# A change to a kernel

A Trainium2 kernel in raw Bass. Each change is traced through the code before it is run; then its result is given, and at the end why.

## The inputs

From the reference program:

~~~python
kernel_name = 'mk_early_fusion_d1_tok_img512_r4_1567cb'
~~~

The reference program's inputs, by name, type and shape:

~~~text
x: float32 [64, 3, 224, 224]
txt: float32 [64, 32, 128]
L0_tok_conv_w: float32 [768, 128]
L0_tok_conv_b: float32 [128]
L0_tok_cls_token: float32 [1, 1, 128]
L0_tok_pos_embed: float32 [1, 197, 128]
L0_tok_ln1_w: float32 [4, 128]
L0_tok_ln1_b: float32 [4, 128]
L0_tok_qkv_w: float32 [4, 128, 384]
L0_tok_qkv_b: float32 [4, 384]
L0_tok_proj_w: float32 [4, 128, 128]
L0_tok_proj_b: float32 [4, 128]
L0_tok_ln2_w: float32 [4, 128]
L0_tok_ln2_b: float32 [4, 128]
L0_tok_fc1_w: float32 [4, 128, 256]
L0_tok_fc1_b: float32 [4, 256]
L0_tok_fc2_w: float32 [4, 256, 128]
L0_tok_fc2_b: float32 [4, 128]
L0_tok_norm_w: float32 [128]
L0_tok_norm_b: float32 [128]
L0_attn_conv_w: float32 [128, 1, 4]
L0_attn_conv_b: float32 [128]
L0_attn_q_w: float32 [128, 128]
L0_attn_mem_w1: float32 [128, 128]
L0_attn_mem_w2: float32 [128, 128]
L0_attn_eta_w1: float32 [128, 128]
L0_attn_eta_w2: float32 [128, 128]
L0_attn_alpha_w1: float32 [128, 128]
L0_attn_alpha_w2: float32 [128, 128]
L0_ffn_gate_w: float32 [128, 16]
L0_ffn_w1: float32 [16, 128, 512]
L0_ffn_b1: float32 [16, 512]
L0_ffn_w2: float32 [16, 512, 128]
L0_ffn_b2: float32 [16, 128]
L0_ffn_sw1: float32 [128, 512]
L0_ffn_sb1: float32 [512]
L0_ffn_sw2: float32 [512, 128]
L0_ffn_sb2: float32 [128]
~~~

## The kernel

This version passes the check below. Parts that the changes do not touch are left out, as marked.

~~~python
from contextlib import ExitStack
import concourse.bass as bass
from concourse import mybir
F32 = mybir.dt.float32
BF16 = mybir.dt.bfloat16
I32 = mybir.dt.int32
U32 = mybir.dt.uint32
ALU = mybir.AluOpType
ACT = mybir.ActivationFunctionType
AX = mybir.AxisListType
B, D, HEADS, HD = 64, 128, 8, 16
DEPTH, HID = 4, 256
NTOK = 197
TC = 99
TB = 2 * TC
PAIRS = B // 2
PW = 2 * TB
KC = 3 * 16 * 16 // 128
TXT = 32
L = NTOK + TXT
T = B * L
EPS = 1e-5
# ... lines 23 to 25 left out
def wait(eng, sem, value):
    if isinstance(value, int) and value <= 0:
        return
    eng.wait_ge(sem, value)
# ... lines 30 to 55 left out
class Sems:
    def __init__(self, nc, ctx, names):
        self.nc, self.all = nc, {}
        for n in names.split():
            self.all[n] = ctx.enter_context(nc.semaphore(n))
    def __getitem__(self, name):
        return self.all[name]
    def clear(self):
        nums = sorted(s.num for s in self.all.values())
        first = nums[0]
        for a, b in zip(nums, nums[1:] + [None]):
            if b != a + 1:
                self.nc.gpsimd.sem_clear(range(first, a + 1))
                first = b
        self.nc.all_engine_barrier()
# ... lines 71 to 88 left out
TURNED_PART, MAXED_PART = 1, 2
NORM_AT = (1, 6, 11, 16, 21, 26)
NORMED = len(NORM_AT)
def layers_phase(nc, g, A):
    with ExitStack() as ctx:
# ... lines 94 to 100 left out
        def sb(name, shape, dt=F32):
            return ctx.enter_context(nc.sbuf_tensor("a_" + name, shape, dt))
# ... lines 103 to 106 left out
        stats, mv, ve, rstd = sb("stats", [TC, 4, 6]), sb("mv", [TC, 4, 2]), sb("ve", [TC, 4]), sb("rstd", [TC, 4])
# ... lines 108 to 117 left out
        ident = sb("ident", [TC, TC], BF16)
        rec = sb("rec", [TC, 16])
        shared = sb("shared", [128, 3 * 2 * KC * TB + KC * D + 4 * D + 2 * PW])
        def places(shapes, at=0):
# ... lines 122 to 140 left out
        e_ve, e_rstd, e_shift = (sb(f"e_{n}", [TC, 4, 1]) for n in ("ve", "rstd", "shift"))
        S = ctx.enter_context(nc.psum_tensor("a_S", [128, 2, 512], F32))
        St = ctx.enter_context(nc.psum_tensor("a_St", [128, 2, 512], F32))
        O, M0, M1, M2 = (ctx.enter_context(nc.psum_tensor(n, [128, 512], F32)) for n in ("a_O", "a_M0", "a_M1", "a_M2"))
# ... lines 145 to 209 left out
        with nc.Block() as block:
# ... lines 211 to 567 left out
            def _(pool):
# ... lines 569 to 638 left out
                def norm(n, part):
# ... lines 640 to 647 left out
                    if part == 5:
                        wait(pool, s["e_xw"], n + 1)
                        rows = g.h[0:TC, 4 * n:4 * n + 4, :]
# ... lines 651 to 654 left out
            def _(dve):
# ... lines 656 to 704 left out
                def attn(l, i, p, even, live, y):
                    nxt, then, last = live(1), live(2), live(-1)
                    def bn(t0):
# ... lines 708 to 795 left out
                def norm(n, part):
# ... lines 797 to 813 left out
                    if part == 5:
                        wait(dve, s["e_xn"], n + 1)
                        wait(dve, s["e_norm"], 16)
                        rows = g.h[0:TC, 4 * n:4 * n + 4, :]
# ... lines 818 to 821 left out
def vit(nc, g, A, ctx):
    g.ident = ctx.enter_context(nc.sbuf_tensor("ident", [128, 128], F32))
    g.neg_half = ctx.enter_context(nc.sbuf_tensor("neg_half", [128, 1], F32))
    g.eps = ctx.enter_context(nc.sbuf_tensor("eps", [128, 1], F32))
    g.h = ctx.enter_context(nc.sbuf_tensor("h", [128, 2 * B, D], F32))
    g.all_mean = ctx.enter_context(nc.sbuf_tensor("all_mean", [128, 128], F32))
# ... lines 828 to 830 left out
def lay_out(np, x, p):
    f = {k: np.asarray(v) for k, v in p.items()}
    xp = np.asarray(x).reshape(B, 3, 14, 16, 14, 16).transpose(0, 1, 3, 5, 2, 4).reshape(B, KC, 128, 196)
    X = np.zeros((B, 128, KC, TB), np.float32)
# ... lines 835 to 839 left out
    rows = np.concatenate([f["cls_token"].reshape(1, D), np.repeat(f["conv_b"][None], NTOK - 1, 0)])
# ... lines 841 to 843 left out
    return {
# ... lines 845 to 850 left out
        "norm": np.repeat(np.stack([f["norm_w"], f["norm_b"]])[None], TC, 0),
        "ident": np.eye(128, dtype=np.float32),
    }
TL = 115
WL = 2 * L
# ... lines 856 to 874 stand in the diff
        gel, arg = ([[sb(f"{n}{p}{k}", [D, WL]) for k in range(2)] for p in range(2)] for n in ("gel", "arg"))
        Tp, Cp = (ctx.enter_context(nc.psum_tensor(n, [128, 512], F32)) for n in ("f_T", "f_C"))
        Up, Zp = ([ctx.enter_context(nc.psum_tensor(f"f_{n}{k}", [128, 512], F32)) for k in range(2)] for n in "UZ")
        txt_in, sent = ([s[f"f_{n}{p}"] for p in range(4)] for n in ("txt", "out"))
        rows = [TC, TC - 1, TC, TC - 1, 2 * TXT]
        def live(n):
            return 0 <= n < PAIRS
        def normed(n, t):
            return g.h[0:TC, 4 * n + t, :] if n < NORMED and t < 4 else y[n % 4][:, t, :]
        def xc(n):
            return g.xT[:, n * WL:(n + 1) * WL]
        with nc.Block() as block:
            @block.sync
            def _(sp):
                for dst, src, sem in ((taps, "taps", "f_taps"), (gate_w, "gate_w", "f_gate_w")):
# ... lines 890 to 893 left out
                for i in range(-LAST, PAIRS):
# ... lines 895 to 900 left out
                    if live(n):
                        wait(sp, s["f_y"], n + 1 - NORMED)
                        for t in range(4):
                            row = n * WL + (t // 2) * L + (t % 2) * TC
                            sp.dma_start(g.hcat[row:row + rows[t], :],
                                         normed(n, t)[0:rows[t]]).then_inc(sent[n % 4], 16)
                for p in range(4):
                    sp.wait_ge(sent[p], 16 * PAIRS)
                sp.wait_ge(s["f_txt"], 16)
            @block.tensor
            def _(pe):
                def down(n):
                    for k in range(2):
                        wait(pe, s["f_gelu"], 2 * n + k + 1)
                        wait(pe, s["f_arg"], 2 * n - 1 + k)
                        nc.tensor.matmul(Zp[k][:, 0:WL], gate_w[:, 2 * k + 1, :], gel[n % 2][k][:],
# ... lines 917 to 947 stand in the diff
                        down(i - 2)
                    if live(i + 1):
                        conv(i + 1)
# ... lines 951 to 955 left out
            def _(act):
                def gelu(n):
                    for k in range(2):
                        wait(act, s["f_up"], 2 * n + k + 1)
                        wait(act, s["f_down"], 2 * n - 3 + k)
                        nc.scalar.activation(gel[n % 2][k][:], Up[k][:, 0:WL], ACT.Gelu).then_inc(s["f_gelu"], 1)
                def normalise(n):
                    wait(act, s["f_shift"], n + 1 - NORMED)
                    wait(act, s["f_z"], n - 3)
                    wait(act, sent[n % 4], 64 * (n // 4))
                    for t in range(4):
# ... lines 967 to 1001 stand in the diff
                    for k in range(2):
                        wait(pool, s["f_tanh"], 2 * n + k + 1)
                        wait(pool, s["f_sum"], 2 * n - 1 + k)
# ... lines 1005 to 1019 stand in the diff
                                            norm[:, 1, :].unsqueeze(1).to_broadcast([TC, 4, D]),
# ... lines 1021 to 1058 stand in the diff
                    wait(dve, s["f_y"], n + 1 - NORMED)
                    wait(dve, txt_in[n % 4], 16 * (n // 4 + 1))
                    wait(dve, s["f_aggr2"], n)
                    for t in range(5):
                        bn = nc.vector.bn_stats(stats2[:, t, :], normed(n, t))
# ... lines 1064 to 1095 stand in the diff
                    nc.vector.tensor_tensor(arg[n % 2][k][:], Zp[k][:, 0:WL], xc(n), ALU.add).then_inc(s["f_arg"], 1)
                for p in range(4):
                    nc.vector.memset(y[p][:, 4, :], 0.0).then_inc(s["f_set"], 1)
                for p in range(2):
# ... lines 1100 to 1131 stand in the diff
        s = Sems(nc, ctx, "g_sum g_set g_mean g_scan g_pair")
        def sb(name, shape, dt=F32):
            return ctx.enter_context(nc.sbuf_tensor("g_" + name, shape, dt))
        mean, zero, one_step = sb("mean", [128, 2, L]), sb("zero", [128, L]), sb("one", [128, 2, L])
# ... lines 1136 to 1169 left out
def memory_phase(nc, g, A):
    with ExitStack() as ctx:
        s = Sems(nc, ctx, "y_load y_set y_xc y_q y_sq y_max y_rinv y_qn y_qT y_q2 y_up y_gelu y_g2 y_down y_hc0 y_hc1 "
                 "y_pre y_h2 y_stats y_aggr y_ve y_rstd y_zn y_zout0 y_zout1 y_turned y_zs y_zst y_logit y_lg")
        def sb(name, shape, dt=F32):
            return ctx.enter_context(nc.sbuf_tensor("y_" + name, shape, dt))
        w = sb("w", [D, 3, D])
        router = sb("router", [D, 16])
        xc = [sb(f"xc{p}", [D, WL + 1]) for p in range(2)]
        junk, ss, rinv = sb("junk", [TL, 4, D]), sb("ss", [TL, 4]), sb("rinv", [TL, 4])
# ... lines 1180 to 1185 left out
        stats, mv, ve, rstd = sb("stats", [TL, 4, 6]), sb("mv", [TL, 4, 2]), sb("ve", [TL, 4]), sb("rstd", [TL, 4])
# ... lines 1187 to 1193 left out
        rows = [TL, TL - 1, TL, TL - 1]
        cols = [(t // 2) * L + (t % 2) * TL for t in range(4)]
        with nc.Block() as block:
# ... lines 1197 to 1320 left out
            def _(dve):
# ... lines 1322 to 1326 left out
                def body(i, p, live):
# ... lines 1328 to 1334 left out
                    if live(1):
# ... lines 1336 to 1341 left out
                        for t in range(4):
                            bn = nc.vector.bn_stats(stats[:, t, :], g.h[0:TL, bass.ds((i + 1) * 4 + t, 1), :]
# ... lines 1344 to 1347 left out
                        for t in range(4):
                            bn = nc.vector.bn_aggr(mv[:, t, :], stats[:, t, :])
# ... lines 1350 to 1375 left out
                run_pairs(dve, body, 3)
        s.clear()
E = 16
CAP = T // E
# ... lines 1380 to 1386 stand in the diff
GROUPS = [[0], [1], [2, 3], [4, 5, 6, 7], [8, 9, 10, 11, 12, 13, 14, 15]]
XROWS, XCOLS = [120, 112, 112, 114], [0, 120, 232, 344]
XL = 120
SLOTS = WL + XCOLS[3] + XL
# ... lines 1391 to 1401 stand in the diff
                 "bounds hot found local inside placed token turned copied y done0 done1 "
                 + " ".join(f"x{e}{m}" for e in range(E) for m in range(2)))
        W = T // 8
        def sb(name, shape, dt=F32):
            return ctx.enter_context(nc.sbuf_tensor("z_" + name, shape, dt))
        sw1, sw2, sb1 = sb("sw1", [D, EH]), sb("sw2", [128, 4, D]), sb("sb1", [128, 4])
        sb2 = sb("sb2", [TL, D])
# ... lines 1409 to 1414 left out
        run64 = prob_run[0:B, :].bitcast(BF16).rearrange("p (e n) -> p e n", n=RUN)
        runx = sb("runx", [128, 8, RUN], BF16)
        wide = sb("wide", [128, 2 * W])
        gt, tie = wide[:, 0:W], wide[:, W:2 * W]
        first, last = sb("first", [B, E]), sb("last", [B, E])
        by_eighth = wide[0:TL, 0:2 * B * E].rearrange("p (c q k e) -> p c q k e", c=2, q=8, k=8)
        run = sb("run", [128, W])
# ... lines 1422 to 1428 stand in the diff
        old = g.h[:].rearrange("p t d -> p (t d)")
        def reuse(pair, pairs, parts=128):
            return old[0:parts, pair * 512:(pair + pairs) * 512]
        tokens_of = [old] * 9 + [g.xT[:]] * (E - 9)
        x = [tokens_of[e][0:XL, (e % 9) * 8 * ROW:(e % 9 + 1) * 8 * ROW].rearrange("p (k n) -> p k n", n=ROW)
             for e in range(E)]
        ew1 = [reuse(21 + p, 1) for p in range(2)]
# ... lines 1436 to 1438 left out
        eb2 = g.xT[0:XL, 18 * WL:18 * WL + E * D].rearrange("p (e d) -> p e d", d=D)
        U = [ctx.enter_context(nc.psum_tensor(f"z_U{n}", [128, 512], F32)) for n in range(4)]
        O = [ctx.enter_context(nc.psum_tensor(f"z_O{p}", [128, 512], F32)) for p in range(2)]
        X, C = (ctx.enter_context(nc.psum_tensor(n, [128, 512], F32)) for n in ("z_X", "z_C"))
        fail = X[:, 0:1].bitcast(I32)
        summed, sent = [s["sum0"], s["sum1"]], [s["sent0"], s["sent1"]]
        ew, done = [s["ew0"], s["ew1"]], [s["done0"], s["done1"]]
# ... lines 1446 to 1456 left out
        def expert_of(n):
            return n - FIRST_EXPERT if 0 <= n - FIRST_EXPERT < E else None
        with nc.Block() as block:
            @block.sync
# ... lines 1461 to 1467 stand in the diff
                for c in range(2):
                    n = TL - c
                    sp.dma_start(g.table[:, D:ROW].rearrange("(b l) e -> l b e", l=L)[c * TL:c * TL + n],
                                 g.logits[0:n, c]).then_inc(s["table"], 16)
                sp.wait_ge(s["t_final"], 3)
                def write(n):
                    for e in GROUPS[n]:
                        sp.dma_start(g.counts[e].rearrange("(k b) n -> k (b n)", k=8),
                                     runx[e::E].rearrange("p b n -> p (b n)")).then_inc(save[n], 16)
# ... lines 1477 to 1499 left out
            def _(pe):
                def up(n, parts=range(4)):
                    u = n - PAIRS
                    if u >= 0:
                        wait(pe, ew[u // 2 % 2], 32 * (u // 4 + 1))
                        wait(pe, s["copied"], u + 1)
                    for k in parts:
                        wait(pe, s["gelu"], 4 * (n - 1) + k + 1)
                        if u < 0:
                            w, m = sw1, g.xT[:, n * WL:(n + 1) * WL]
                        else:
                            w, m = ew1[u // 2 % 2], eT[u % 2][:, 0:WL]
                        nc.tensor.matmul(U[k][:, 0:WL], w[:, k * 128:(k + 1) * 128], m, start=True,
                                         stop=True).then_inc(s["up"], 1)
                def down(n, tiles=range(4)):
                    u = n - PAIRS
                    w = sw2 if u < 0 else ew2[u // 2 % 2]
                    rows, cols = (TL, COLS) if u < 0 else (XL, XCOLS)
                    wait(pe, summed[n % 2], n // 2)
                    wait(pe, s["gelu"], 4 * (n + 1))
                    for t in tiles:
                        to = O[n % 2][0:rows, t * D:(t + 1) * D]
# ... lines 1522 to 1535 left out
                def turn_prob(k):
                    wait(pe, s["r_prob"], 2)
                    for q in (2 * k, 2 * k + 1):
                        for c in range(2):
                            n, at = TL - c, q % 2 * L + c * TL
                            mm = nc.tensor.transpose((X, C, O[0], O[1])[k][:, at:at + n],
                                                     by_eighth[0:n, c, q].rearrange("p k e -> p (k e)"),
                                                     g.ident[0:n, 0:n])
                    mm.then_inc(s["r_turn"], 1)
                def count(k):
                    wait(pe, s["t_count"], k + 1)
                    wait(pe, s["t_step"], k)
# ... lines 1548 to 1567 stand in the diff
                up(0)
                turned = found = 0
                for n in range(PAIRS + UNITS):
# ... lines 1571 to 1579 left out
                    if len(bits) == 2:
                        up(n + 1, range(2))
                        count(bits[0])
                        up(n + 1, range(2, 4))
                        down(n, range(1))
                        count(bits[1])
# ... lines 1586 to 1600 stand in the diff
                    down(n, range(2))
                    if n == LAST_BIT + 1:
                        pe.wait_ge(s["t_step"], BITS)
                        pe.wait_ge(s["t_pref"], 1)
                        nc.tensor.matmul(C[:, 0:1], same[:], n_gt[:], start=True, stop=False)
                        nc.tensor.matmul(C[:, 0:1], ahead[:], run[:, W - 1:W], start=False, stop=True).then_inc(s["t_off"], 1)
                    if n == LAST_BIT + 2:
# ... lines 1608 to 1617 stand in the diff
                    u = n - PAIRS
                    for k in range(4):
                        wait(act, s["up"], 4 * n + k + 1)
                        wait(act, s["down"], n - 1)
                        bias = sb1[:, k:k + 1] if u < 0 else eb1[:, u // 2, k:k + 1]
                        nc.scalar.activation(gel[n % 2][:, k, 0:WL], U[k][:, 0:WL], ACT.Gelu_apprx_tanh,
                                             bias=bias).then_inc(s["gelu"], 1)
                def copy_x(u):
                    wait(act, s["turned"], u + 1)
                    wait(act, s["up"], 4 * (PAIRS + u - 1))
# ... lines 1628 to 1630 left out
                def send(n):
                    p = n % 2
                    act.wait_ge(summed[p], n // 2 + 1)
                    rows = out[n * WL:(n + 1) * WL, :].rearrange("(b l) d -> l b d", b=2)
# ... lines 1635 to 1652 left out
            def _(pool):
                def gather(e, rounds=range(4)):
                    if e < 9:
                        wait_summed(pool, ((e + 1) * 8 * ROW - 1) // 512)
                    else:
                        wait(pool, s["up"], 4 * (((e - 8) * 8 * ROW - 1) // WL + 1))
                    for r in rounds:
                        wait(pool, s["token"], 4 * e + r + 1)
                        for t in range(2):
                            k = 2 * r + t
                            n = XL
                            nc.gpsimd.indirect_dma_start(
                                out=x[e][0:n, k, :], out_offset=None, in_=g.table[:, :],
                                in_offset=bass.IndirectOffsetOnAxis(g.token[0:n, e, k:k + 1].bitcast(U32), 0))\
                                .then_inc(x_in[e][r // 2], 16)
# ... lines 1668 to 1684 left out
                pool.wait_ge(s["load"], 112)
                for n in range(PAIRS):
                    wait_summed(pool, n // 2 - 1)
                    h2 = g.h[0:TL, 4 * n:4 * n + 4, :]
                    nc.gpsimd.tensor_tensor(h2, h2, sb2[:].unsqueeze(1).to_broadcast([TL, 4, D]),
                                            ALU.add).then_inc(s["bias"], 1)
                pool.wait_ge(s["table"], 32)
                for e in range(AHEAD):
                    gather(e)
                for p in range(2):
# ... lines 1695 to 1702 stand in the diff
            def _(dve):
                def total_of(n):
                    u = n - PAIRS
                    p = n % 2
                    wait(dve, s["down"], n + 1)
                    if u < 0:
                        wait(dve, sent[p], 32 * (n // 2))
                        wait(dve, s["bias"], n + 1)
                        nc.vector.tensor_tensor(ys[p][:], O[p][0:TL, :].rearrange("p (t d) -> p t d", t=4),
                                                g.h[0:TL, 4 * n:4 * n + 4, :], ALU.add).then_inc(summed[p], 1)
# ... lines 1713 to 1773 left out
                    nc.vector.tensor_copy(runx[:, :, BLK], before[:]).then_inc(s["t_final"], 1)
                    dve.wait_ge(s["t_final"], 2)
                    nc.vector.tensor_tensor(runx[:, :, BLK + 2], before[:], runx[:, :, BLK], ALU.subtract).then_inc(s["t_final"], 1)
                def one_hot(e):
                    n = group[e]
                    es = GROUPS[n]
                    if e == es[0]:
                        dve.wait_ge(back[n], 16 * len(es))
                        at = slice(es[0], es[-1] + 1)
                        nc.vector.tensor_tensor(first[:, at], run64[:, at, BLK], run64[:, at, BLK + 2],
                                                ALU.add).then_inc(s["bounds"], 1)
                        dve.wait_ge(s["bounds"], 2 * n + 1)
                        nc.vector.tensor_tensor(last[:, at], first[:, at], run64[:, at, BLK - 1],
                                                ALU.add).then_inc(s["bounds"], 1)
                        dve.wait_ge(s["bounds"], 2 * n + 2)
                    nc.vector.tensor_scalar(hot[e % 2], order[:], first[:, e:e + 1], None,
                                            ALU.is_ge).then_inc(s["hot"], 1)
                    dve.wait_ge(s["hot"], 2 * e + 1)
# ... lines 1792 to 1811 stand in the diff
                nc.vector.memset(zero[:], 0.0).then_inc(s["t_set"], 1)
                def wide_b(a):
                    return a.unsqueeze(2).to_broadcast([TL, B, E])
                for c in range(2):
                    lg = g.logits[:, c]
                    nc.vector.tensor_reduce(mx[:, c, :], lg, AX.X, ALU.max).then_inc(s["r_max"], 1)
                    dve.wait_ge(s["r_max"], c + 1)
                    nc.vector.tensor_tensor(lg, lg, wide_b(mx[:, c, :]), ALU.subtract).then_inc(s["r_sub"], 1)
# ... lines 1820 to 1837 left out
                for n in range(PAIRS + UNITS):
                    bits, e = bits_of(n), expert_of(n)
                    for k in bits:
                        settle(k)
                        if k + 1 < BITS:
                            search(k + 1)
                        else:
# ... lines 1845 to 1864 stand in the diff
def constants(np):
    p = np.arange(128)
    same = (p[:, None] % E == p[None, :] % E).astype(np.float32)
    first = np.array([m * WL + c for m in range(2) for c in XCOLS])
    return {
# ... lines 1870 to 1876 stand in the diff
    return {
        "txt": np.asarray(txt).reshape(B * TXT, D),
        "taps": np.ascontiguousarray(np.concatenate([a["conv_w"][:, 0, :], a["conv_b"][:, None]], 1)),
        "gate_w": np.ascontiguousarray(np.stack([a["eta_w1"], a["eta_w2"], a["alpha_w1"], a["alpha_w2"]], 1)),
# ... lines 1881 to 1888 left out
def build(nc, A, out):
    with ExitStack() as ctx:
        g = Core()
        vit(nc, g, A, ctx)
        g.xT = ctx.enter_context(nc.sbuf_tensor("xT", [D, T], F32))
        g.logits = ctx.enter_context(nc.sbuf_tensor("logits", [TL, 2, B, E], F32))
        g.token = ctx.enter_context(nc.sbuf_tensor("token", [XL, E, 8], I32))
# ... lines 1896 to 1907 left out
def kernel(x, txt, **params):
# ... lines 1909 to 1911 left out
    def part(prefix):
# ... lines 1913 to 1916 left out
    A = {k: nc.dram_tensor(f"in_{k}", v.shape, mybir.dt.from_np(v.dtype), kind="ExternalInput").ap()
# ... lines 1918 to 1922 left out
~~~

## The check

Each version is built for the chip and then run in the instruction-level simulator with its race detector on. The run must end, and the outputs must be finite and agree with the reference within bounds. A version can fail by a data race, a semaphore race, a deadlock, NaN or inf, wrong values, a read of memory that it has not written, or a refusal by the build. The simulator fills memory that was never written with NaN and refuses most reads of bytes that still belong to an earlier tile.

## Change 1, to the kernel above

~~~diff
--- before.py
+++ after.py
@@ -856,19 +856,18 @@
 def fuse_phase(nc, g, A):
     LAST = 7
     with ExitStack() as ctx:
-        s = Sems(nc, ctx, "f_taps f_gate_w f_txt f_set f_diag f_centred "
+        s = Sems(nc, ctx, "f_taps f_gate_w f_txt f_set f_diag "
                  + " ".join(f"f_txt{p} f_out{p}" for p in range(4)) +
-                 " f_stats f_aggr f_ve f_rstd f_shift f_xn f_xw f_y f_stats2 f_aggr2 f_ve2 f_rstd2 "
-                 "f_z f_turned f_zT f_conv f_xc f_up f_gelu f_down f_arg f_tanh f_sum")
+                 " f_stats f_aggr f_ve f_rstd f_shift f_xn f_xw f_y f_stats2 f_aggr2 f_ve2 f_rstd2 f_shift2 "
+                 "f_z f_turned f_zT f_first f_conv f_xc f_up f_gelu f_down f_arg f_tanh f_sum")
         def sb(name, shape, dt=F32):
             return ctx.enter_context(nc.sbuf_tensor("f_" + name, shape, dt))
         taps, gate_w, norm = sb("taps", [D, 5]), sb("gate_w", [D, 4, D]), g.norm
-        centre, tap_diag, diag = sb("centre", [D, D]), sb("tap_diag", [D, 4, D]), sb("diag", [D, 4, D])
+        diag = sb("diag", [D, 3, D])
         stats, stats2 = sb("stats", [TC, 4, 6]), sb("stats2", [TC, 5, 6])
-        mv, ve, rstd, shift = ([sb(f"{n}{p}", [TC, 4, w]) for p in range(2)]
-                               for n, w in (("mv", 2), ("ve", 1), ("rstd", 1), ("shift", 1)))
-        mv2, ve2 = sb("mv2", [TC, 5, 2]), sb("ve2", [TC, 5, 1])
-        rstd2 = [sb(f"rstd2{p}", [TC, 5, 1]) for p in range(2)]
+        mv, mv2 = sb("mv", [TC, 4, 2]), sb("mv2", [TC, 5, 2])
+        ve, nm, rstd, shift = ([sb(f"{n}{p}", [TC, 4, 1]) for p in range(2)] for n in ("ve", "nm", "rstd", "shift"))
+        ve2, nm2, rstd2, shift2 = ([sb(f"{n}2{p}", [TC, 5, 1]) for p in range(2)] for n in ("ve", "nm", "rstd", "shift"))
         y = [sb(f"y{p}", [TC, 5, D]) for p in range(4)]
         z = [sb(f"z{p}", [TC, 5, D]) for p in range(2)]
         zT = [sb(f"zT{p}", [D, 2, L + 3]) for p in range(2)]
@@ -917,31 +916,31 @@
                                          start=True, stop=True).then_inc(s["f_down"], 1)
                 def conv(n):
                     if n == 0:
-                        pe.wait_ge(s["f_diag"], 6)
+                        pe.wait_ge(s["f_diag"], 3)
                     wait(pe, s["f_zT"], n + 1)
                     wait(pe, s["f_xc"], n)
-                    for k in range(4):
+                    for k in range(3):
                         mm = nc.tensor.matmul(Cp[:, 0:WL].rearrange("p (b l) -> p b l", b=2), diag[:, k, :],
-                                              zT[n % 2][:, :, k:k + L], start=(k == 0), stop=(k == 3))
+                                              zT[n % 2][:, :, k:k + L], start=(k == 0), stop=(k == 2))
                     mm.then_inc(s["f_conv"], 1)
                 def turn(n):
                     wait(pe, s["f_z"], n + 1)
                     wait(pe, s["f_zT"], n)
+                    wait(pe, s["f_first"], n)
                     for t in range(4):
-                        at = (t // 2) * NTOK + (t % 2) * TC
+                        at = (t // 2) * L + (t % 2) * TC
                         nc.tensor.transpose(Tp[:, at:at + rows[t]], z[n % 2][0:rows[t], t, :],
                                             g.ident[0:rows[t], 0:rows[t]])
-                    nc.tensor.transpose(Tp[:, 2 * NTOK:WL], z[n % 2][0:rows[4], 4, :],
-                                        g.ident[0:rows[4], 0:rows[4]]).then_inc(s["f_turned"], 1)
+                    for b in range(2):
+                        of = slice(b * TXT, (b + 1) * TXT)
+                        mm = nc.tensor.transpose(Tp[:, b * L + NTOK:(b + 1) * L], z[n % 2][of, 4, :], g.ident[of, of])
+                    mm.then_inc(s["f_turned"], 1)
                 def up(n):
                     wait(pe, s["f_xc"], n + 1)
                     for k in range(2):
                         wait(pe, s["f_gelu"], 2 * n - 1 + k)
                         nc.tensor.matmul(Up[k][:, 0:WL], gate_w[:, 2 * k, :], xc(n),
                                          start=True, stop=True).then_inc(s["f_up"], 1)
-                pe.wait_ge(s["f_diag"], 5)
-                nc.tensor.matmul(Cp[:], centre[:], tap_diag[:].rearrange("p k d -> p (k d)"),
-                                 start=True, stop=True).then_inc(s["f_centred"], 1)
                 pe.wait_ge(s["f_gate_w"], 16)
                 for i in range(-LAST, PAIRS + 3):
                     if live(i - 2):
@@ -967,35 +966,35 @@
                         a = nc.scalar.activation(y[n % 4][:, t, :], g.h[0:TC, 4 * n + t, :], ACT.Identity,
                                                  bias=shift[n % 2][:, t, :], scale=rstd[n % 2][:, t, :])
                     a.then_inc(s["f_xn"], 1)
-                def conv_out(n):
-                    wait(act, s["f_conv"], n + 1)
-                    nc.scalar.activation(xc(n), Cp[:, 0:WL], ACT.Identity, bias=taps[:, 4:5]).then_inc(s["f_xc"], 1)
+                def normalise_again(n):
+                    wait(act, s["f_shift2"], n + 1)
+                    wait(act, s["f_turned"], n - 1)
+                    for t in range(5):
+                        a = nc.scalar.activation(z[n % 2][:, t, :], normed(n, t), ACT.Identity,
+                                                 bias=shift2[n % 2][:, t, :], scale=rstd2[n % 2][:, t, :])
+                    a.then_inc(s["f_z"], 1)
                 def turned_out(n):
                     wait(act, s["f_turned"], n + 1)
                     wait(act, s["f_conv"], n - 1)
-                    nc.scalar.activation(zT[n % 2][:, :, 3:3 + NTOK],
-                                         Tp[:, 0:2 * NTOK].rearrange("p (b l) -> p b l", b=2), ACT.Copy)
-                    nc.scalar.activation(zT[n % 2][:, :, 3 + NTOK:],
-                                         Tp[:, 2 * NTOK:WL].rearrange("p (b l) -> p b l", b=2),
+                    nc.scalar.activation(zT[n % 2][:, :, 3:], Tp[:, 0:WL].rearrange("p (b l) -> p b l", b=2),
                                          ACT.Copy).then_inc(s["f_zT"], 1)
                 def tanh(n):
                     for k in range(2):
                         wait(act, s["f_arg"], 2 * n + k + 1)
                         nc.scalar.activation(arg[n % 2][k][:], arg[n % 2][k][:], ACT.Tanh,
                                              scale=0.5).then_inc(s["f_tanh"], 1)
-                act.wait_ge(s["f_taps"], 16)
                 act.wait_ge(s["f_set"], 1 + 4 + 2)
                 for i in range(-LAST, PAIRS + 3):
                     if live(i - 1):
                         gelu(i - 1)
                     if NORMED <= i + 6 < PAIRS:
                         normalise(i + 6)
-                    if live(i + 1):
-                        conv_out(i + 1)
+                    if live(i - 2):
+                        tanh(i - 2)
+                    if live(i + 3):
+                        normalise_again(i + 3)
                     if live(i + 2):
                         turned_out(i + 2)
-                    if live(i - 2):
-                        tanh(i - 2)
             @block.gpsimd
             def _(pool):
                 def sums(n):
@@ -1005,15 +1004,14 @@
                         nc.gpsimd.tensor_tensor(g.gate_sum[:, k, :], g.gate_sum[:, k, :], arg[n % 2][k][:],
                                                 ALU.add).then_inc(s["f_sum"], 1)
                 def second_rstd(n):
-                    wait(pool, s["f_aggr2"], n + 1)
-                    wait(pool, s["f_rstd2"], n)
-                    nc.gpsimd.tensor_tensor(ve2[:, :, 0], mv2[:, :, 1], g.eps[0:TC, 0:1].to_broadcast([TC, 5]),
-                                            ALU.add).then_inc(s["f_ve2"], 1)
-                    wait(pool, s["f_ve2"], n + 1)
+                    wait(pool, s["f_ve2"], 2 * (n + 1))
                     wait(pool, s["f_z"], n - 1)
-                    nc.gpsimd.tensor_tensor(rstd2[n % 2][:, :, 0], ve2[:, :, 0],
+                    nc.gpsimd.tensor_tensor(rstd2[n % 2][:, :, 0], ve2[n % 2][:, :, 0],
                                             g.neg_half[0:TC, 0:1].to_broadcast([TC, 5]),
                                             ALU.pow).then_inc(s["f_rstd2"], 1)
+                    wait(pool, s["f_rstd2"], n + 1)
+                    nc.gpsimd.tensor_tensor(shift2[n % 2][:, :, 0], nm2[n % 2][:, :, 0], rstd2[n % 2][:, :, 0],
+                                            ALU.mult).then_inc(s["f_shift2"], 1)
                 def bias(n):
                     wait(pool, s["f_xw"], n + 1 - NORMED)
                     nc.gpsimd.tensor_tensor(y[n % 4][:, 0:4, :], y[n % 4][:, 0:4, :],
@@ -1021,38 +1019,37 @@
                                             ALU.add).then_inc(s["f_y"], 1)
                 def first_rstd(n):
                     p = n % 2
-                    wait(pool, s["f_aggr"], n + 1 - NORMED)
-                    wait(pool, s["f_rstd"], n - 1 - NORMED)
-                    nc.gpsimd.tensor_tensor(ve[p][:, :, 0], mv[p][:, :, 1], g.eps[0:TC, 0:1].to_broadcast([TC, 4]),
-                                            ALU.add).then_inc(s["f_ve"], 1)
-                    wait(pool, s["f_ve"], n + 1 - NORMED)
+                    wait(pool, s["f_ve"], 2 * (n + 1 - NORMED))
                     wait(pool, s["f_xn"], n - 1 - NORMED)
                     nc.gpsimd.tensor_tensor(rstd[p][:, :, 0], ve[p][:, :, 0],
                                             g.neg_half[0:TC, 0:1].to_broadcast([TC, 4]),
                                             ALU.pow).then_inc(s["f_rstd"], 1)
+                    wait(pool, s["f_rstd"], n + 1 - NORMED)
+                    nc.gpsimd.tensor_tensor(shift[p][:, :, 0], nm[p][:, :, 0], rstd[p][:, :, 0],
+                                            ALU.mult).then_inc(s["f_shift"], 1)
                 nc.gpsimd.memset(g.gate_sum[:], 0.0).then_inc(s["f_set"], 1)
                 pool.wait_ge(s["f_set"], 1 + 4 + 2)
                 for i in range(-LAST, PAIRS + 4):
+                    if NORMED <= i + 6 < PAIRS:
+                        first_rstd(i + 6)
                     if live(i - 3):
                         sums(i - 3)
                     if live(i + 4):
                         second_rstd(i + 4)
                     if NORMED <= i + 5 < PAIRS:
                         bias(i + 5)
-                    if NORMED <= i + 7 < PAIRS:
-                        first_rstd(i + 7)
             @block.vector
             def _(dve):
-                def scale(n):
-                    wait(dve, s["f_rstd2"], n + 1)
-                    wait(dve, s["f_turned"], n - 1)
-                    done = 4 if n < NORMED else 0
-                    if done:
-                        nc.vector.tensor_tensor(z[n % 2][:, 0:4, :], g.h[0:TC, 4 * n:4 * n + 4, :],
-                                                rstd2[n % 2][:, 0:4, :].to_broadcast([TC, 4, D]), ALU.mult)
-                    nc.vector.tensor_tensor(z[n % 2][:, done:5, :], y[n % 4][:, done:5, :],
-                                            rstd2[n % 2][:, done:5, :].to_broadcast([TC, 5 - done, D]),
-                                            ALU.mult).then_inc(s["f_z"], 1)
+                def first_part(n):
+                    if n == 0:
+                        dve.wait_ge(s["f_taps"], 16)
+                    wait(dve, s["f_zT"], n + 1)
+                    nc.vector.tensor_scalar(xc(n), Tp[:, 0:WL], taps[:, 3:4], taps[:, 4:5], ALU.mult,
+                                            ALU.add).then_inc(s["f_first"], 1)
+                def conv_sum(n):
+                    wait(dve, s["f_conv"], n + 1)
+                    wait(dve, s["f_first"], n + 1)
+                    nc.vector.tensor_tensor(xc(n), Cp[:, 0:WL], xc(n), ALU.add).then_inc(s["f_xc"], 1)
                 def second_stats(n):
                     if n == 0:
                         dve.wait_ge(s["f_set"], 1 + 4 + 2)
@@ -1064,32 +1061,35 @@
                     bn.then_inc(s["f_stats2"], 1)
                 def second_aggr(n):
                     wait(dve, s["f_stats2"], n + 1)
-                    wait(dve, s["f_ve2"], n)
+                    wait(dve, s["f_ve2"], 2 * n)
                     for t in range(5):
                         bn = nc.vector.bn_aggr(mv2[:, t, :], stats2[:, t, :])
                     bn.then_inc(s["f_aggr2"], 1)
+                    wait(dve, s["f_aggr2"], n + 1)
+                    wait(dve, s["f_shift2"], n - 1)
+                    nc.vector.tensor_scalar(ve2[n % 2][:, :, 0], mv2[:, :, 1], EPS, None, ALU.add).then_inc(s["f_ve2"], 1)
+                    nc.vector.tensor_scalar(nm2[n % 2][:, :, 0], mv2[:, :, 0], -1.0, None, ALU.mult).then_inc(s["f_ve2"], 1)
                 def weight(n):
                     wait(dve, s["f_xn"], n + 1 - NORMED)
                     nc.vector.tensor_tensor(y[n % 4][:, 0:4, :], y[n % 4][:, 0:4, :],
                                             norm[:, 0, :].unsqueeze(1).to_broadcast([TC, 4, D]),
                                             ALU.mult).then_inc(s["f_xw"], 1)
-                def first_shift(n):
-                    p = n % 2
-                    wait(dve, s["f_rstd"], n + 1 - NORMED)
-                    wait(dve, s["f_xn"], n - 1 - NORMED)
-                    nc.vector.scalar_tensor_tensor(shift[p][:, :, 0], mv[p][:, :, 0], -1.0, rstd[p][:, :, 0],
-                                                   ALU.mult, ALU.mult).then_inc(s["f_shift"], 1)
                 def first_stats(n):
                     wait(dve, s["f_aggr"], n - NORMED)
                     for t in range(4):
                         bn = nc.vector.bn_stats(stats[:, t, :], g.h[0:TC, 4 * n + t, :])
                     bn.then_inc(s["f_stats"], 1)
                 def first_aggr(n):
-                    wait(dve, s["f_stats"], n + 1 - NORMED)
-                    wait(dve, s["f_shift"], n - 1 - NORMED)
+                    p, m = n % 2, n - NORMED
+                    wait(dve, s["f_stats"], m + 1)
+                    wait(dve, s["f_ve"], 2 * m)
                     for t in range(4):
-                        bn = nc.vector.bn_aggr(mv[n % 2][:, t, :], stats[:, t, :])
+                        bn = nc.vector.bn_aggr(mv[:, t, :], stats[:, t, :])
                     bn.then_inc(s["f_aggr"], 1)
+                    wait(dve, s["f_aggr"], m + 1)
+                    wait(dve, s["f_shift"], m - 1)
+                    nc.vector.tensor_scalar(ve[p][:, :, 0], mv[:, :, 1], EPS, None, ALU.add).then_inc(s["f_ve"], 1)
+                    nc.vector.tensor_scalar(nm[p][:, :, 0], mv[:, :, 0], -1.0, None, ALU.mult).then_inc(s["f_ve"], 1)
                 def argument(n, k):
                     wait(dve, s["f_down"], 2 * n + k + 1)
                     wait(dve, s["f_sum"], 2 * n - 3 + k)
@@ -1100,32 +1100,25 @@
                     nc.vector.memset(zT[p][:, :, 0:3], 0.0).then_inc(s["f_set"], 1)
                 for i in range(-LAST, PAIRS + 3):
                     if i == 4 - LAST:
-                        nc.vector.tensor_tensor(centre[:], g.ident[:], g.all_mean[:], ALU.subtract).then_inc(s["f_diag"], 1)
                         dve.wait_ge(s["f_taps"], 16)
-                        for k in range(4):
-                            nc.vector.tensor_scalar(tap_diag[:, k, :], g.ident[:], taps[:, k:k + 1], None,
+                        for k in range(3):
+                            nc.vector.tensor_scalar(diag[:, k, :], g.ident[:], taps[:, k:k + 1], None,
                                                     ALU.mult).then_inc(s["f_diag"], 1)
-                    if i == 5 - LAST:
-                        dve.wait_ge(s["f_centred"], 1)
-                        nc.vector.tensor_copy(diag[:].rearrange("p k d -> p (k d)"), Cp[:]).then_inc(s["f_diag"], 1)
-                    if live(i + 3):
-                        scale(i + 3)
+                    if live(i + 1):
+                        first_part(i + 1)
                     if live(i + 4):
                         second_stats(i + 4)
-                    if NORMED <= i + 6 < PAIRS:
-                        first_shift(i + 6)
+                        second_aggr(i + 4)
+                    if live(i - 2):
+                        argument(i - 2, 0)
+                        argument(i - 2, 1)
+                    if NORMED <= i + 5 < PAIRS:
+                        weight(i + 5)
                     if NORMED <= i + 7 < PAIRS:
                         first_stats(i + 7)
-                    if live(i + 4):
-                        second_aggr(i + 4)
-                    if NORMED <= i + 5 < PAIRS:
-                        weight(i + 5)
-                    if live(i - 2):
-                        argument(i - 2, 0)
-                    if NORMED <= i + 7 < PAIRS:
                         first_aggr(i + 7)
-                    if live(i - 2):
-                        argument(i - 2, 1)
+                    if live(i + 1):
+                        conv_sum(i + 1)
         s.clear()
 def gate_phase(nc, g):
     with ExitStack() as ctx:
@@ -1380,7 +1373,7 @@
 EH = 512
 BLK = L
 ROW = D + E
-RUN = BLK + 4
+RUN = BLK + 3
 ROWS = [TL, TL - 1, TL, TL - 1]
 COLS = [(t // 2) * L + (t % 2) * TL for t in range(4)]
 BITS = 30
@@ -1391,11 +1384,11 @@
 FIRST_BIT = 1
 LAST_BIT = FIRST_BIT + 2 * (BITS // 5) - 1
 FIRST_EXPERT = LAST_BIT + 4
-AHEAD = 12
+AHEAD = 13
 def tail_phase(nc, g, A, out):
     UNITS = 2 * E
     with ExitStack() as ctx:
-        s = Sems(nc, ctx, "load_w load ew0 ew1 gel_pad eb2 bias b_part up gelu down sum0 sum1 sent0 sent1 "
+        s = Sems(nc, ctx, "load_w load ew0 ew1 gel_pad eb2 bias up gelu down sum0 sum1 sent0 sent1 "
                  "r_max r_sub r_exp r_sum r_inv r_prob r_turn r_copy scored table "
                  "t_set t_cand t_pre t_count t_total t_step t_gt t_tie t_pref t_off t_need t_sel t_run t_runoff "
                  "t_first t_rel t_start t_final save0 save1 save2 save3 save4 back0 back1 back2 back3 back4 "
@@ -1422,7 +1415,7 @@
         same, ahead = sb("same", [128, 128]), sb("ahead", [128, 128])
         cand, pre = (sb(n, [128, 1], I32) for n in ("cand", "pre"))
         cnt, n_gt, need, zero = sb("cnt", [128, 1]), sb("n_gt", [128, 1]), sb("need", [128, 1]), sb("zero", [128, 1])
-        before, base = sb("before", [128, 8]), sb("base", [128, 8])
+        before, block_no = sb("before", [128, 8]), sb("block_no", [128, 8])
         slot, order = sb("slot", [XL, 8]), sb("order", [B, SLOTS])
         hot = [gt[0:B, p * SLOTS // 2:(p + 1) * SLOTS // 2].bitcast(BF16) for p in range(2)]
         local, inside, junk = sb("local", [XL, 4]), sb("inside", [XL, 4]), sb("junk", [XL, 4, BLK])
@@ -1461,7 +1454,7 @@
             def _(sp):
                 for dst, src in ((sw1, "sw1"), (sb1, "sb1"), (sw2, "sw2")):
                     sp.dma_start(dst[:], A[src]).then_inc(s["load_w"], 16)
-                for dst, src in ((same, "same_expert"), (sb2, "sb2"), (ahead, "ahead"), (base, "base"), (slot, "slot"),
+                for dst, src in ((same, "same_expert"), (sb2, "sb2"), (ahead, "ahead"), (block_no, "block_no"), (slot, "slot"),
                                  (order, "order"), (eb1, "eb1")):
                     sp.dma_start(dst[:], A[src]).then_inc(s["load"], 16)
                 sp.wait_ge(s["scored"], 2)
@@ -1548,20 +1541,16 @@
                     wait(pe, s["r_copy"], 4)
                     nc.tensor.matmul(C[:, 0:1], same[:], cnt[:], start=True, stop=True).then_inc(s["t_total"], 1)
                 def find(e, r, turned):
+                    n_r = 4 * e + r
                     if r == 0:
                         wait(pe, s["t_start"], 1)
                         wait(pe, s["hot"], 2 * (e + 1))
-                    wait(pe, s["token"], 4 * e + 2 * r)
+                    wait(pe, s["token"], n_r - 1)
                     wait(pe, s["copied"], turned)
-                    for k in range(4):
-                        at = r * WL + XCOLS[k]
-                        bank, to = (C, X)[k // 2], k % 2 * 256
-                        one = hot[e % 2][:, at:at + XL]
-                        nc.tensor.matmul(bank[0:XL, to:to + BLK], one, run64[:, e, 0:BLK], start=True, stop=True)
-                        for part in range(2):
-                            mm = nc.tensor.matmul(bank[0:XL, to + BLK:to + BLK + 2], one,
-                                                  run64[:, e, BLK + 2 * part:BLK + 2 * part + 2],
-                                                  start=(part == 0), stop=(part == 1))
+                    for t in range(2):
+                        at = r // 2 * WL + XCOLS[r % 2 * 2 + t]
+                        mm = nc.tensor.matmul((C, X)[r % 2][0:XL, t * 256:t * 256 + RUN], hot[e % 2][:, at:at + XL],
+                                              run64[:, e, :], start=True, stop=True)
                     mm.then_inc(s["found"], 1)
                 pe.wait_ge(s["load_w"], 48)
                 pe.wait_ge(s["gel_pad"], 2)
@@ -1586,15 +1575,20 @@
                         down(n, range(1, 4))
                         continue
                     if n + 1 < PAIRS + UNITS:
-                        up(n + 1)
+                        up(n + 1, range(2))
+                    if e is not None:
+                        find(e, 0, turned)
+                        found += 1
+                    if n + 1 < PAIRS + UNITS:
+                        up(n + 1, range(2, 4))
                     if n == 0:
                         for k in range(4):
                             turn_prob(k)
                         pe.wait_ge(s["r_copy"], 4)
                         pe.wait_ge(s["load"], 112)
                     if e is not None:
-                        find(e, 0, turned)
-                        found += 2
+                        find(e, 1, turned)
+                        found += 1
                     if PAIRS <= n + 2 < PAIRS + UNITS:
                         turn_x(n + 2 - PAIRS, found)
                         turned += 1
@@ -1608,10 +1602,13 @@
                         pe.wait_ge(s["t_run"], 1)
                         pe.wait_ge(s["t_need"], 1)
                         nc.tensor.matmul(C[:, 0:1], ahead[:], run[:, W - 1:W], start=True, stop=True).then_inc(s["t_runoff"], 1)
+                    if e is not None:
+                        find(e, 2, turned)
+                        found += 1
                     down(n, range(2, 4))
                     if e is not None:
-                        find(e, 1, turned)
-                        found += 2
+                        find(e, 3, turned)
+                        found += 1
             @block.scalar
             def _(act):
                 def gelu(n):
@@ -1695,8 +1692,8 @@
                     pool.wait_ge(sent[p], 16 * PAIRS)
                 for e in range(E):
                     scatter(e)
-                    if AHEAD + e // 2 < E:
-                        gather(AHEAD + e // 2, (0, 1) if e % 2 == 0 else (2, 3))
+                    if AHEAD + e // 4 < E:
+                        gather(AHEAD + e // 4, (e % 4,))
                 for p in range(2):
                     pool.wait_ge(done[p], 128 * (E // 2))
             @block.vector
@@ -1792,20 +1789,22 @@
                     nc.vector.scalar_tensor_tensor(out=hot[e % 2], in0=order[:], scalar=last[:, e:e + 1],
                                                    in1=hot[e % 2], op0=ALU.is_lt, op1=ALU.mult).then_inc(s["hot"], 1)
                 def tokens(e, r):
-                    n_r = 2 * e + r
-                    two = [bank[:].rearrange("p (t n) -> p t n", n=256) for bank in (C, X)]
+                    n_r, p = 4 * e + r, r % 2
+                    bank = (C, X)[p][0:XL, :].rearrange("p (t n) -> p t n", n=256)
+                    at = local[:, 2 * p:2 * p + 2]
                     dve.wait_ge(s["found"], n_r + 1)
-                    for k in range(2):
-                        nc.vector.tensor_tensor(local[:, 2 * k:2 * k + 2], slot[:, 4 * r + 2 * k:4 * r + 2 * k + 2],
-                                                two[k][0:XL, :, BLK], ALU.subtract).then_inc(s["local"], 1)
-                    for k in range(4):
-                        dve.wait_ge(s["local"], 2 * n_r + 1 + k // 2)
-                        nc.vector.tensor_scalar(junk[:, k, :], two[k // 2][0:XL, k % 2, 0:BLK], local[:, k:k + 1], None,
+                    nc.vector.tensor_tensor(at, slot[:, 2 * r:2 * r + 2], bank[:, :, BLK],
+                                            ALU.subtract).then_inc(s["local"], 1)
+                    dve.wait_ge(s["local"], 2 * n_r + 1)
+                    nc.vector.tensor_tensor(at, at, bank[:, :, BLK + 2], ALU.subtract).then_inc(s["local"], 1)
+                    dve.wait_ge(s["local"], 2 * n_r + 2)
+                    for t in range(2):
+                        k = 2 * p + t
+                        nc.vector.tensor_scalar(junk[:, k, :], bank[:, t, 0:BLK], local[:, k:k + 1], None,
                                                 ALU.is_le, ALU.add, accum_out=inside[:, k:k + 1]).then_inc(s["inside"], 1)
-                    for k in range(2):
-                        dve.wait_ge(s["inside"], 4 * n_r + 2 * k + 2)
-                        nc.vector.tensor_tensor(g.token[:, e, 4 * r + 2 * k:4 * r + 2 * k + 2], two[k][0:XL, :, BLK + 1],
-                                                inside[:, 2 * k:2 * k + 2], ALU.add).then_inc(s["token"], 1)
+                    dve.wait_ge(s["inside"], 2 * n_r + 2)
+                    nc.vector.scalar_tensor_tensor(g.token[:, e, 2 * r:2 * r + 2], bank[:, :, BLK + 1], float(BLK),
+                                                   inside[:, 2 * p:2 * p + 2], ALU.mult, ALU.add).then_inc(s["token"], 1)
                 for p in range(2):
                     nc.vector.memset(gel[p][:, :, WL:], 0.0).then_inc(s["gel_pad"], 1)
                 nc.vector.memset(cand[:], 1 << (BITS - 1)).then_inc(s["t_cand"], 1)
@@ -1845,20 +1844,19 @@
                             chosen()
                     if n == FIRST_BIT - 1:
                         dve.wait_ge(s["load"], 112)
-                        nc.vector.tensor_copy(runx[:, :, BLK + 1], base[:]).then_inc(s["b_part"], 1)
-                        dve.wait_ge(s["b_part"], 1)
-                        nc.vector.tensor_tensor(runx[:, :, BLK + 3], base[:], runx[:, :, BLK + 1],
-                                                ALU.subtract).then_inc(s["t_final"], 1)
+                        nc.vector.tensor_copy(runx[:, :, BLK + 1], block_no[:]).then_inc(s["t_final"], 1)
                     if n == LAST_BIT + 1:
                         ranked()
                         placed()
                     if e is not None:
                         tokens(e, 0)
+                        tokens(e, 1)
                         if e + 1 < E:
                             one_hot(e + 1)
+                        tokens(e, 2)
                     total_of(n)
                     if e is not None:
-                        tokens(e, 1)
+                        tokens(e, 3)
                     if expert_of(n + 1) == 0:
                         one_hot(0)
         s.clear()
@@ -1870,7 +1868,7 @@
         "same_expert": same, "ahead": same * (p[:, None] // E < p[None, :] // E).astype(np.float32),
         "slot": (first[None, :] + np.arange(XL)[:, None]).astype(np.float32),
         "order": np.repeat(np.arange(SLOTS, dtype=np.float32)[None], B, 0),
-        "base": ((p[:, None] // E * 8 + np.arange(8)[None, :]) * BLK).astype(np.float32),
+        "block_no": (p[:, None] // E * 8 + np.arange(8)[None, :]).astype(np.float32),
     }
 def lay_out_rest(np, txt, attn, ffn):
     a, f = ({k: np.asarray(v) for k, v in d.items()} for d in (attn, ffn))
~~~

### Trace

1. Hunks in order.
 - Fuse header: drops semaphore f_centred, adds f_shift2 and f_first. Buffers centre and tap_diag go, diag shrinks to [D,3,D], mv is single, and nm, nm2, shift2 and paired ve2 are added.
 - PE: conv uses 3 taps; turn writes Tp at stride L and turns the text as two 32-row transposes; the centring matmul goes.
 - ACT: conv_out goes, normalise_again(n) writes z, one turned_out copy remains, tanh moves.
 - Pool: both rstd helpers also make the shift; the order changes.
 - DVE: scale and first_shift go; first_part and conv_sum arrive; aggr helpers make ve and nm; the order changes.
 - Tail: RUN 233 to 232, AHEAD 12 to 13, b_part dropped, base becomes block_no, find/tokens become four rounds per expert, gather split by quarters.

2. Does the arithmetic of the fuse phase hold? z was x*rstd with centring inside diag; now z = x*rstd2 + shift2, with `nm2[n % 2][:, :, 0], rstd2[n % 2][:, :, 0]` multiplied, which is -mean*rstd. Diag is then plain taps. Tap k reads zT at k:k+L behind three zero columns, so tap 3 is the unshifted column. first_part gives Tp*taps[3] + taps[4], and conv_sum adds taps 0 to 2. Bias is applied once. Equal to before.

3. Tp layout: with L = 229, tiles go to 0:99, 99:197, 229:328, 328:426; text to 197:229 and 426:458. All 458 columns are written, so both `Tp[:, 0:WL]` readers see defined data. zT[:, :, 3:] is [128,2,229], matching.

4. Are the text transposes legal? For b=1, z[32:64] and g.ident[32:64,32:64] both start at partition 32, a legal row tile, and the output starts at partition 0. Question: b=0 sits in row tile 0 and b=1 in row tile 32, both writing bank Tp with nothing between them. The Trainium skill's PSUM page says different row tiles may not write one bank at once and that the pair can raise a collision on silicon. Both are on the PE queue, and the TensorE page says matmuls on different row groups overlap. This stays open as a hardware hazard. Whether the check's race detector models overlap between two instructions of one queue is not shown by the code.

5. Tp hand-over. turn(n) waits f_z n+1, f_zT n and f_first n. first_part(n) waits f_zT n+1, so ACT has finished its read before DVE reads the bank, and turn(n+1) waits for f_first n+1. No two engines touch Tp together. Cp: conv(n) waits f_xc n, conv_sum(n) waits f_conv n+1. Closed. conv_sum rereads xc(n) after `wait(dve, s["f_first"], n + 1)`, which covers the same-engine read; up and argument follow f_xc.

6. Statistics buffers. second_aggr(n) waits f_ve2 2n, so mv2's earlier readers are done. It waits f_aggr2 n+1 before ve2 and nm2, and f_shift2 n-1, meaning second_rstd(n-2) finished with that parity. For n=0 these are non-positive and skipped; for n=5: f_ve2 10, f_aggr2 6, f_shift2 4. Pool waits f_ve2 2(n+1), then f_z n-1, so normalise_again(n-2) has left rstd2 and shift2. The second Pool op waits f_rstd2 n+1. The first-norm chain is the same with m = n-6: f_ve 2m, f_aggr m+1, f_shift m-1. Each counter has one incrementing engine, so no mixed increments.

7. Does ACT read y safely? normalise_again(n) waits f_shift2 n+1, which follows second_stats(n), which waits f_y, txt_in and f_set. Normalise waits f_z n-3 before rewriting y[n % 4]: normalise_again(n-4) done. z: f_turned n-1 frees the parity. Only the last of five activations increments, and the PSUM page states ScalarE is strict FIFO. Closed.

8. Cycle search at a middle trip i. DVE first_part(i+1) needs turned_out(i+1), ACT trip i-1. second_aggr(i+4) needs f_shift2 i+3, second_rstd(i+2), Pool trip i-2. argument(i-2) needs down(i-2), first on PE in trip i. conv_sum(i+1) needs conv(i+1), needing f_zT i+2 and f_xc i+1, both earlier. Pool first_rstd(i+6) needs DVE trip i-1; sums(i-3) needs tanh from ACT trip i-1; second_rstd(i+4) needs DVE trip i and f_z from trip i-1; bias(i+5) needs weight in DVE trip i, whose f_xn is from ACT trip i-1. ACT tanh(i-2) needs argument; normalise_again(i+3) needs Pool trip i-1; turned_out(i+2) needs turn(i+2), whose exact call is left out but whose waits are met by DVE's first_part(i+1). No cycle. At start, diag is written at i=-3 and conv(0) waits f_diag 3; at the end live() bounds all users alike.

9. Tail counts. `n_r = 4 * e + r`: found and token gain one per round, local and inside two. Gather waits token 4e+r+1, columns 2r and 2r+1 exactly. find(n_r) waits token n_r-1, so round n_r-2 released bank (C, X)[r % 2]. For e=1, r=0: token 3 means rounds 0 to 2, covering C. DVE reads the other bank while PE writes. Closed.

10. Values. block_no is at most 7*8+7 = 63, exact in bf16; token = block*229 + inside, formerly base with a residual. local = slot - BLK column - BLK+2 column, the two halves formerly added in PSUM. Last index BLK+2 = 231 fits RUN 232, and t*256+232 stays in a 512-column bank. The scalar_tensor_tensor has one PSUM tensor input, legal. t_final still reaches 3: block_no copy, before copy, remainder. The load count is still seven, 112. prob_run's size is left out; run64 now needs 16*232/2 words, and whether that definition follows RUN is not printed.

11. Units. turn_x at n=30 (e=14) gets found = 4*14+2 = 58; DVE does tokens(e,0) and (e,1) before one_hot and tokens(e,2), so 58 is reached without find 2. find(e,2) waits copied = turned, now before the second half of down(n). copy_x(u) waits turned and up 4*(PAIRS+u-1), that is up(30) for n=30, already issued. The ACT loop is left out; a send(n) ahead of that copy would close a cycle.

12. hot parity: one_hot(e+1) overwrites what find(e-1,3) read, and tokens(e-1,3) already waited found. AHEAD 13: gather(12) waits up 4*11 and tokens of expert 12, n=28, without any later need. Experts 13, 14, 15 take e = 0 to 11, four quarters each; scatter(11) precedes expert 15's last round, and expert 15's turn comes later. x[15] ends at 8064 words, below eb2 at 8244.

13. Weighing: no counter, bank or value fault is certain. The riskiest new access is the DVE read of Tp next to ACT, closed by `wait(dve, s["f_zT"], n + 1)` and `wait(pe, s["f_first"], n)`. Residual doubt is step 4's row tiles and the unseen ACT order. The forecast is a pass.

Verdict before the run: it passes the check (chance of passing: 78 in 100).

### Result

The version failed with a data race.

~~~text
PsumBankConflict: PSUM bank conflict (core 0): PE WRITE(f_T) and the earlier PE WRITE(f_T) both use PSUM bank 0, partitions 0-31, and nothing orders them: the earlier instruction is PE instruction #17893 and engine PE is only synchronized with PE instructions through #17888. PSUM collision: two Tensor Engine matmuls from different row tiles (stationary operands at SBUF partitions 0 and 32, tiling mode 32x128) write the same PSUM bank quadrant (partitions 0-127 and 0-127) without ordering. The PE array runs different row tiles of one tiling mode concurrently; on trn2 this is NRT error 1004 (PSUM_COLLISION) at 4 or more fp32 columns per matmul and silently wrong sums at 1-2 columns.
Prior Instruction I-34239 :  PE Matmult out=[dt.float32@f_T_set+197:[[512, 128], [1, 32]]] in=[dt.float32@ident_set:[[128, 32], [1, 32]], dt.float32@f_z0_set+512:[[640, 32], [1, 128]]] start_tensor_calc=True stop_tensor_calc=True is_transpose=True tile_size=(32, 128) tile_position=(0, 0) 
Current Instruction I-34240 :  PE Matmult out=[dt.float32@f_T_set+426:[[512, 128], [1, 32]]] in=[dt.float32@ident_set+4128:[[128, 32], [1, 32]], dt.float32@f_z0_set+20992:[[640, 32], [1, 128]]] start_tensor_calc=True stop_tensor_calc=True is_transpose=True tile_size=(32, 128) tile_position=(32, 0)  update:S[f_turned]++1
~~~

## Trying a fix

Step 4 found it: instructions I-34239 and I-34240 are the `b` loop's transposes in `turn`, into `f_T` columns 197 and 426 from tile positions (0, 0) and (32, 0). Both text halves must leave one row tile while keeping stride `L` in `Tp`.

~~~diff
--- before.py
+++ after.py
@@ -932,8 +932,8 @@
                         nc.tensor.transpose(Tp[:, at:at + rows[t]], z[n % 2][0:rows[t], t, :],
                                             g.ident[0:rows[t], 0:rows[t]])
-                    for b in range(2):
-                        of = slice(b * TXT, (b + 1) * TXT)
-                        mm = nc.tensor.transpose(Tp[:, b * L + NTOK:(b + 1) * L], z[n % 2][of, 4, :], g.ident[of, of])
-                    mm.then_inc(s["f_turned"], 1)
+                    nc.tensor.matmul(Tp[:, 0:WL].rearrange("p (b l) -> p b l", b=2)[:, :, NTOK:L],
+                                     z[n % 2][0:rows[4], 4, :],
+                                     g.ident[0:rows[4], 0:rows[4]].rearrange("p (b l) -> p b l", b=2),
+                                     start=True, stop=True).then_inc(s["f_turned"], 1)
                 def up(n):
                     wait(pe, s["f_xc"], n + 1)
~~~

One identity matmul over partitions 0 to 63 writes both 32-column runs, 197:229 and 426:458, so no instruction of `turn` uses a row tile at partition 32. `conv` already uses three-dimensional operands, and `f_turned` still gains one per pair. The first `start=True` clears only bits, not the other columns. New risk is small; the larger doubt is a later fault hidden so far, chiefly the left-out ACT order around `copy_x` and `send`. Chance of passing: 73 in 100.

The patched version passed the check.

The run confirms that one matmul in place of the pair ends the race and that nothing further fails the check; the patched version was not run on a chip. It cures the fault, keeping stride `L` and the single copy in `turned_out`. It gives up transpose mode for the text: an ordinary product with the identity. "must leave one row tile" is too strong, since a semaphore wait between the two writes would also order them. The printed lines show no other such place.

## Why change 1 failed

The deciding rule stands in the Trainium skill's PSUM page and in the message: two TensorE writes from different row tiles of one tiling mode into one bank and quadrant need ordering beyond queue order, and disjoint columns do not help. The fault exists on the chip too, as error 1004 at four or more fp32 columns. Before the change, a single 64-partition transpose starting at partition 0 wrote the text, so no second row tile existed.

The trace in hindsight. Step 4 named the row tiles and the shared bank, then left the pair "open as a hardware hazard" on the ground that the detector's treatment of one queue is not shown. Step 13 turned that into "no counter, bank or value fault is certain" and forecast a pass. The assumption was that queue order might satisfy the check. The printed slices, with no wait between the two trips of `b`, together with the PSUM page's sentence that software must synchronize different row tiles, already made the fault present on every call of `turn`. The check's own list includes a data race.

Step 3 is right that all 458 columns are addressed, but that does not bear on the collision. Step 5's "No two engines touch Tp together" holds, yet it covers only pairs of engines and misses two writes by one.

Step 13 also called the DVE read of `Tp` the riskiest new access, although its waits order it; the unordered pair was the one in step 4. Step 11's doubt about the left-out ACT order led to no fault: the patched version ran to the end. Step 6's "For n=0 these are non-positive and skipped" holds for `f_ve2` and `f_shift2` but not for `f_aggr2`, whose wait is n + 1 = 1; this too has no effect on the result.

To carry over. When one PE transpose or matmul is split into several whose operands start at different 32-partition offsets, check whether they write the same PSUM bank and quadrant in one tiling mode with no wait or explicit drain between them; queue order does not separate row tiles of one tiling mode.
